# A change to a kernel

A Trainium2 kernel in raw Bass. Each change is traced through the code before it is run; then its result is given, and at the end why.

## The inputs

The reference program's inputs, by name, type and shape:

~~~text
L0_attn_x: float32 [4, 1024, 128]
L0_attn_Wqkv_w: float32 [384, 128]
L0_attn_Wqkv_b: float32 [384]
L0_attn_gn_w: float32 [128]
L0_attn_gn_b: float32 [128]
L0_attn_out_w: float32 [128, 128]
L0_attn_out_b: float32 [128]
L0_ffn_router_w: float32 [16, 128]
L0_ffn_bias: float32 [16]
L0_ffn_gate_w: float32 [16, 128, 128]
L0_ffn_up_w: float32 [16, 128, 128]
L0_ffn_down_w: float32 [16, 128, 128]
L0_ffn_sh_gate_w: float32 [128, 256]
L0_ffn_sh_up_w: float32 [128, 256]
L0_ffn_sh_down_w: float32 [256, 128]
~~~

## The kernel

This version passes the check below. Parts that the changes do not touch are left out, as marked.

~~~python
from contextlib import ExitStack
import concourse.bass as bass
from concourse import mybir
F32 = mybir.dt.float32
F32R = mybir.dt.float32r
U32 = mybir.dt.uint32
ALU = mybir.AluOpType
ACT = mybir.ActivationFunctionType
AX = mybir.AxisListType
P = 128
HEAD = 4
EPS = 1e-5
GROUPS, PER_GROUP = 4, 4
TOP_GROUPS, TOP_K = 2, 4
ROUTED_SCALE = 2.5
SHARED = 2
BLOCK = 512
TILES = BLOCK // P
NEAR_ZERO = 2.0 ** -24
def macaron_kernel(nc, x, Wqkv_w, Wqkv_b, gn_w, gn_b, out_w, out_b, router_w, bias,
                   gate_w, up_w, down_w, sh_gate_w, sh_up_w, sh_down_w, out):
    BATCH, SEQ, D = x.shape
    E = router_w.shape[0]
    UNITS = SHARED + E
    PAIR = 2 * UNITS
    BT = SEQ // P
    NBLK = BATCH * SEQ // BLOCK
# ... lines 28 to 39 stand in the diff
    ATT_OPS = 20
    assert D == P and BT * P == SEQ and NBLK == 2 * BATCH and E == GROUPS * PER_GROUP
    x_v = x.rearrange("b (p j) d -> b p j d", j=BT)
    out_v = out.rearrange("b (p h j) d -> b h p j d", h=2, j=TILES)
    ctx = ExitStack()
    with ctx:
        def sb(name, shape, dt=F32):
            return ctx.enter_context(nc.sbuf_tensor(name, shape, dt))
        def pb(name):
            return ctx.enter_context(nc.psum_tensor(name, [P, 512], F32))
        def sem(name):
            return ctx.enter_context(nc.semaphore(name))
        X = sb("X", [P, BATCH * BT, P])
# ... lines 53 to 58 stand in the diff
        SU = sb("SU", [P, SUS, BLOCK])
        A = sb("A", [P, SLOTS, BLOCK])
        A_hi = sb("A_hi", [P, SLOTS, BLOCK], F32R)
        A_lo = sb("A_lo", [P, SLOTS, BLOCK], F32R)
        CB = sb("CB", [P, E, BLOCK])
# ... lines 64 to 88 left out
        masked = sb("masked", [P, TILES, E])
        top8 = sb("top8", [P, TILES, 8])
        idx8 = sb("idx8", [P, TILES, 8], U32)
        hot = sb("hot", [P, TILES, E, TOP_K])
        emask = sb("emask", [P, TILES, E])
# ... lines 94 to 111 stand in the diff
        Wv_in = sb("Wv_in", [P, P])
        Wo_in = sb("Wo_in", [P, P])
        WkT = sb("WkT", [P, P])
        WvT = sb("WvT", [P, P])
        WoT = sb("WoT", [P, P])
        bk = sb("bk", [P, 1])
        bvb = sb("bvb", [P, P])
        bob = sb("bob", [P, P])
        gw = sb("gw", [P, 1])
        gb = sb("gb", [P, 1])
# ... lines 122 to 127 left out
        XA = sb("XA", [P, BT, P + 1])
        XAT = sb("XAT", [P, BT, P])
# ... lines 130 to 132 left out
        P1 = sb("P1", [P, P])
# ... lines 134 to 136 left out
        Mf = sb("Mf", [P, P])
# ... lines 138 to 148 left out
        gsc1 = sb("gsc1", [P, 1])
        gms = sb("gms", [P, 1])
        gsh = sb("gsh", [P, 1])
# ... lines 152 to 159 stand in the diff
        prepP = pb("prepP")
        backP = pb("backP")
        attP = pb("attP")
        combT = nc.dram_tensor("combT", [STEPS, E, BLOCK], F32, kind="Internal").ap()
        x_first, x_rest = sem("x_first"), sem("x_rest")
        w_in = [sem(f"w_in{i}") for i in range(1 + E // ESEM)]
        router_in, small_in = sem("router_in"), sem("small_in")
        const_seq = sem("const_seq")
        w_hi_done, w_lo_done = sem("w_hi_done"), sem("w_lo_done")
        setup_psum, setup_sb = sem("setup_psum"), sem("setup_sb")
        gate_done, up_done, down_done = sem("gate_done"), sem("up_done"), sem("down_done")
        silu_done, mul_done = sem("silu_done"), sem("mul_done")
        weighted, pool_weighted = sem("weighted"), sem("pool_weighted")
        high_done, low_done = sem("high_done"), sem("low_done")
# ... lines 174 to 184 stand in the diff
        att_pe = sem("att_pe")
        att_act = sem("att_act")
        xa_ready = sem("xa_ready")
        attended = sem("attended")
# ... lines 189 to 196 left out
        def _(sp):
# ... lines 198 to 206 left out
            for g in range(E // ESEM):
                for i, w in enumerate((gate_w, up_w, down_w)):
                    sp.dma_start(W_in[:, SHARED + g * ESEM:SHARED + (g + 1) * ESEM, i, :],
                                 w[g * ESEM:(g + 1) * ESEM].rearrange("e k m -> k e m")
                                 ).then_inc(w_in[1 + g], 16)
                if g == 0:
# ... lines 213 to 229 stand in the diff
                dst = out_v[bass.ds(blk // 2, 1), bass.ds(blk % 2, 1)]
                sp.dma_start(dst.rearrange("b h p j d -> (b h p) j d"),
                             X[:, bass.ds(blk * TILES, TILES), :]).then_inc(stored, 16)
            spread_weights(0, True)
            with sp.Fori(1, NBLK + 1) as t:
# ... lines 235 to 241 left out
        def _(pool):
            def split_low(unit):
                pool.wait_ge(w_hi_done, unit + 1)
                pool.tensor_tensor(W_lo[:, unit, :, :], W_in[:, unit, :, :],
                                   W_hi[:, unit, :, :].bitcast(F32),
                                   ALU.subtract).then_inc(w_lo_done, 1)
            def split_activations(n, slot):
                pool.wait_ge(high_done, n + 1)
                pool.tensor_tensor(A_lo[:, slot, :], A[:, slot, :], A_hi[:, slot, :].bitcast(F32),
                                   ALU.subtract).then_inc(low_done, 1)
            def step_rstd(t):
                pool.wait_ge(stats_seq, 4 * (t + 1))
                pool.tensor_tensor(rstd[:, :], vareps[:, :], half[:, 0:TILES],
# ... lines 255 to 260 stand in the diff
            pool.wait_ge(const_seq, 3)
            pool.affine_select(out=ident[:, :], in_=ident[:, :], compare_op=ALU.not_equal, fill=1.0,
                               base=0, pattern=[[-1, P]], channel_multiplier=1).then_inc(const_seq, 1)
            step_rstd(0)
            pool.memset(before[:, :, :, :], 1.0).then_inc(const_seq, 1)
            pool.memset(XA[:, :, :], 1.0).then_inc(const_seq, 1)
# ... lines 267 to 275 left out
            pool.affine_select(out=heads, in_=heads, compare_op=ALU.is_ge, fill=0.0, base=0,
                               pattern=[[-HEAD, P // HEAD], [0, HEAD]],
                               channel_multiplier=1).then_inc(const_seq, 1)
            pool.wait_ge(const_seq, 11)
            pool.affine_select(out=heads, in_=heads, compare_op=ALU.is_ge, fill=0.0, base=HEAD - 1,
                               pattern=[[HEAD, P // HEAD], [0, HEAD]],
                               channel_multiplier=-1).then_inc(const_seq, 1)
            def pair(p, first, attention, last):
# ... lines 284 to 318 stand in the diff
        @block.tensor
        def _(pe):
            def product(dst, hi_w, lo_w, hi_x, lo_x, start, stop):
                pe.matmul(dst, hi_w, hi_x, start=start, stop=False)
                pe.matmul(dst, lo_w, hi_x, start=False, stop=False)
                return pe.matmul(dst, hi_w, lo_x, start=False, stop=stop)
            def down(n, u, t):
# ... lines 326 to 329 left out
                product(yP[:, :], W_hi[:, w, 2, :], W_lo[:, w, 2, :], A_hi[:, u % SLOTS, :],
                        A_lo[:, u % SLOTS, :], w == 0, w == UNITS - 1).then_inc(down_done, 1)
            def transpose_back(t):
                pe.wait_ge(y_copied, t + 1)
                for j in range(TILES):
# ... lines 335 to 414 stand in the diff
                    if u < PAIR:
                        if first and u < UNITS:
                            pe.wait_ge(w_lo_done, u + 1)
                        if w == 0:
                            pe.wait_ge(xt_lo_ready, t0 + s + 1)
                        for i, (dst, done, left) in enumerate(((gateP[u % 2], gate_done, silu_done),
                                                               (upP[u % 2], up_done, mul_done))):
                            if not (first and u < 2):
                                pe.wait_ge(left, n + u - 1)
                            product(dst[:, :], W_hi[:, w, i, :], W_lo[:, w, i, :], XT_hi[:, s, :],
# ... lines 425 to 439 stand in the diff
                        attention_stage(u, p - ATT0)
            pe.wait_ge(const_seq, IDENT_AT)
# ... lines 442 to 458 stand in the diff
        def _(act):
            def split_high(unit):
                if unit == 0:
                    act.wait_ge(w_in[0], 48)
                if unit >= SHARED and (unit - SHARED) % ESEM == 0:
                    act.wait_ge(w_in[1 + (unit - SHARED) // ESEM], 48)
                act.copy(W_hi[:, unit, :, :], W_in[:, unit, :, :]).then_inc(w_hi_done, 1)
# ... lines 466 to 474 stand in the diff
                ins.then_inc(xn_ready, 1)
            def next_high(t, q):
                act.wait_ge(xt_done, t + 1)
                act.copy(XT_hi[:, q, :], prepP[:, :]).then_inc(xt_hi_ready, 1)
            def route_silu(t):
                act.wait_ge(route_seq, ROUTE_OPS * t + 3)
                act.activation(sil[:, :, :], lg[:, :, :], ACT.Silu).then_inc(silu_route, 1)
            def copy_weights(t):
# ... lines 483 to 511 stand in the diff
                n, t0 = PAIR * p, 2 * p
                for u in range(PAIR + (LAG + 1 if last else 0)):
                    w, s = u % UNITS, u // UNITS
                    if w == LAG and not (first and s == 0):
                        copy_y(t0 + s - 1)
                    if u < PAIR:
                        act.wait_ge(gate_done, n + u + 1)
# ... lines 519 to 526 stand in the diff
                            act.wait_ge(mul_done, n + v + 1)
                        else:
                            act.wait_ge(*weighted_by(t0 + v // UNITS, v % UNITS))
# ... lines 530 to 541 stand in the diff
                        if w == 17:
# ... lines 543 to 576 stand in the diff
        def _(dve):
            def merge_stats(seq, base, halves, nmean_out, var_out, tmp):
                dve.wait_ge(seq, base + 1)
                dve.tensor_tensor(tmp[:, 0, :], halves[:, :, 1], halves[:, :, 4], ALU.add)
                dve.tensor_tensor(tmp[:, 1, :], halves[:, :, 1], halves[:, :, 4], ALU.subtract)
# ... lines 582 to 588 left out
                dve.tensor_tensor(var_out, tmp[:, 3, :], tmp[:, 4, :], ALU.add).then_inc(seq, 1)
            def stats(t, blk):
                for j in range(TILES):
                    ins = dve.bn_stats(bst[:, j, :], X[:, bass.ds(blk * TILES + j, 1), :]
# ... lines 593 to 603 stand in the diff
                if part == 0:
                    dve.wait_ge(logits_done, t + 1)
                    flat = prepP[:, 0:TILES * E]
# ... lines 607 to 677 left out
                if part == 7:
# ... lines 679 to 684 left out
                    dve.tensor_reduce(wsum[:, :], wsel[:, :, :], AX.X, ALU.add).then_inc(norm_seq, 1)
                    dve.wait_ge(norm_seq, 3 * t + 1)
                    dve.tensor_scalar(wsum[:, :], wsum[:, :], 1e-20, None, ALU.add).then_inc(norm_seq, 1)
                    dve.wait_ge(norm_seq, 3 * t + 2)
# ... lines 689 to 695 stand in the diff
                xb = X[:, bass.ds(blk * TILES, TILES), :].rearrange("p j d -> p (j d)")
                dve.scalar_tensor_tensor(xb, backP[:, :], 0.5, xb, ALU.mult,
# ... lines 698 to 721 stand in the diff
                                             ALU.mult, ALU.add)
                    dve.scalar_tensor_tensor(rv[:, :], bvb[:, :], float(SEQ), attP[:, P:2 * P],
# ... lines 724 to 730 stand in the diff
                    dve.wait_ge(att_seq, v + 9)
                    dve.tensor_tensor(Mm[:, :], Mf[:, :], blk1[:, :], ALU.mult).then_inc(att_seq, 1)
                if u == 25:
                    dve.wait_ge(att_pe, 12 * b + 7)
                    dve.wait_ge(att_act, 6 * b + 5)
# ... lines 736 to 742 stand in the diff
                    dve.tensor_copy(gmean[:, :], attP[:, 2 * P:2 * P + 1])
                    dve.tensor_tensor(dev[:, :], chmean[:, :], attP[:, 2 * P:2 * P + 1],
                                      ALU.subtract).then_inc(att_seq, 1)
# ... lines 746 to 756 stand in the diff
                    dve.tensor_tensor(gms[:, :], gmean[:, :], gsc1[:, :], ALU.mult)
                    dve.tensor_scalar(ATs[:, :], AT[:, 0:P], gsc1[:, :], None, ALU.mult).then_inc(att_seq, 1)
                    dve.wait_ge(att_seq, v + 17)
                    dve.tensor_tensor(gsh[:, :], gb[:, :], gms[:, :], ALU.subtract).then_inc(att_seq, 1)
                    dve.wait_ge(att_seq, v + 18)
                    dve.scalar_tensor_tensor(z1[:, :], AT[:, P:P + 1], gsc1[:, :], gsh[:, :],
# ... lines 763 to 792 stand in the diff
                                  ALU.mult).then_inc(weighted, 1)
            def pair(p, first, attention, last):
                n, t0 = PAIR * p, 2 * p
                for u in range(PAIR):
                    w, s = u % UNITS, u // UNITS
                    if w in (13, 14) and not (last and s == 1):
                        dve.wait_ge(route_seq, ROUTE_OPS * (t0 + s + 1) + (21 if w == 13 else 22))
                    if not (first and u == 0):
                        weight(p, u - 1, first)
                    dve.wait_ge(silu_done, n + u + 1)
                    dve.wait_ge(up_done, n + u + 1)
                    if w < SHARED:
                        if not (first and u < SLOTS):
                            dve.wait_ge(low_done, n + u + 1 - SLOTS)
                        dst = A[:, u % SLOTS, :]
                    else:
                        if (w - SUS) in POOL_WEIGHTED:
# ... lines 810 to 816 stand in the diff
                        if w == 0:
                            if first and s == 0:
                                dve.wait_ge(x_rest, 16 * BATCH)
# ... lines 820 to 848 stand in the diff
            residual(STEPS - 1, NBLK - 1)
_INS = ["L0_attn_x", "L0_attn_Wqkv_w", "L0_attn_Wqkv_b", "L0_attn_gn_w", "L0_attn_gn_b",
        "L0_attn_out_w", "L0_attn_out_b", "L0_ffn_router_w", "L0_ffn_bias", "L0_ffn_gate_w",
# ... lines 852 to 871 left out
~~~

## The check

Each version is built for the chip and then run in the instruction-level simulator with its race detector on. The run must end, and the outputs must be finite and agree with the reference within bounds. A version can fail by a data race, a semaphore race, a deadlock, NaN or inf, wrong values, a read of memory that it has not written, or a refusal by the build. The simulator fills memory that was never written with NaN and refuses most reads of bytes that still belong to an earlier tile. The race detector takes semaphore waits and drains, with what follows from them, as order. Queue order serves between TensorE's matmuls and transposes, except in the row-tile case below; on another engine it does not order a compute instruction's write after an earlier compute instruction's read, whatever the distance. It also counts as data races, when nothing orders them, two engines on one PSUM bank and 32-partition quadrant, reads included; two matmuls from different row tiles of one tiling mode into one bank and quadrant; and two Pool instructions in which different Q7 cores both read or both write the same 16 partitions, the cores being counted from each operand's start partition. A wait on an engine's compute instruction covers its earlier compute instructions. Most reads of SBUF or PSUM bytes last written under another tensor's name are refused, padding included.

## Change 1, to the kernel above

~~~diff
--- before.py
+++ after.py
@@ -28,12 +28,14 @@
     STEPS = 2 * NBLK
     PAIRS = STEPS // 2
     LAST = PAIRS - 1
-    ATT0, ATT1 = 1, BATCH + 1
+    ATT0, ATT1 = 2, BATCH + 2
     LAG = 4
     SUS = 3
     SLOTS = 4
     POOL_WEIGHTED = (9, 11, 13, 15)
     ESEM = 4
+    CSEM = 2
+    AHEAD = 8
     ROUTE_OPS = 27
     IDENT_AT = 4
     CONSTS = 12
@@ -53,6 +55,7 @@
         W_in = sb("W_in", [P, UNITS, 3, P])
         W_hi = sb("W_hi", [P, UNITS, 3, P], F32R)
         W_lo = sb("W_lo", [P, UNITS, 3, P], F32R)
+        XT = sb("XT", [P, BLOCK])
         XT_hi = sb("XT_hi", [P, 2, BLOCK], F32R)
         XT_lo = sb("XT_lo", [P, 2, BLOCK], F32R)
         S = sb("S", [P, 2, BLOCK])
@@ -94,18 +97,18 @@
         wsel = sb("wsel", [P, TILES, E])
         wsum = sb("wsum", [P, TILES])
         wrec = sb("wrec", [P, TILES])
-        comb = sb("comb", [P, TILES, E])
-        CT = sb("CT", [E, BLOCK])
+        comb = sb("comb", [P, P])
+        CT = sb("CT", [E * TILES, P])
         ones = sb("ones", [P, P])
         ident = sb("ident", [P, P])
+        warm = sb("warm", [P, 1])
         half = sb("half", [P, BT])
         before = sb("before", [P, TILES, GROUPS, GROUPS])
         enum = sb("enum", [P, TILES, E, TOP_K])
         blk1 = sb("blk1", [P, P])
         blkm = sb("blkm", [P, P])
         R_in = sb("R_in", [E, P])
-        RT_hi = sb("RT_hi", [P, E], F32R)
-        RT_lo = sb("RT_lo", [P, E], F32R)
+        RT = sb("RT", [P, E])
         ebias = sb("ebias", [P, TILES, E])
         Wq = sb("Wq", [P, P + 1])
         Wk_in = sb("Wk_in", [P, P])
@@ -152,8 +155,8 @@
         z1 = sb("z1", [P, 1])
         zb = sb("zb", [P, P])
         ATs = sb("ATs", [P, P])
-        Bm = sb("Bm", [P, P])
-        brow = sb("brow", [P, P])
+        Bm = P1
+        brow = Mf
         gateP = [pb("gateP0"), pb("gateP1")]
         upP = [pb("upP0"), pb("upP1")]
         yP = pb("yP")
@@ -174,11 +177,12 @@
         y_copied, y_back, x_updated = sem("y_copied"), sem("y_back"), sem("x_updated")
         stats_seq, rstd_ready, xn_ready = sem("stats_seq"), sem("rstd_ready"), sem("xn_ready")
         xt_done, xt_hi_ready, xt_lo_ready = sem("xt_done"), sem("xt_hi_ready"), sem("xt_lo_ready")
+        xt_ready = sem("xt_ready")
         logits_done, silu_route, route_seq = sem("logits_done"), sem("silu_route"), sem("route_seq")
         norm_seq = sem("norm_seq")
         z_ready, row_added = sem("z_ready"), sem("row_added")
         ct_done, ct_ready, ct_stored = sem("ct_done"), sem("ct_ready"), sem("ct_stored")
-        cb_in = [sem(f"cb_in{i}") for i in range(E // ESEM)]
+        cb_in = [sem(f"cb_in{i}") for i in range(E // CSEM)]
         stored = sem("stored")
         att_seq = sem("att_seq")
         att_pow = sem("att_pow")
@@ -213,17 +217,28 @@
                     sp.dma_start(X[:, TILES:BT, :], x_v[0][:, TILES:BT, :]).then_inc(x_rest, 16)
             for b in range(1, BATCH):
                 sp.dma_start(X[:, b * BT:(b + 1) * BT, :], x_v[b]).then_inc(x_rest, 16)
+            for dst, src in ((Wq[:, 0:P], Wqkv_w[0:P]),
+                             (Wq[:, P:P + 1], Wqkv_b[0:P].unsqueeze(1)),
+                             (Wk_in[:, :], Wqkv_w[P:2 * P]),
+                             (Wv_in[:, :], Wqkv_w[2 * P:3 * P]),
+                             (Wo_in[:, :], out_w),
+                             (bk[:, :], Wqkv_b[P:2 * P].unsqueeze(1)),
+                             (gw[:, :], gn_w.unsqueeze(1)),
+                             (gb[:, :], gn_b.unsqueeze(1)),
+                             (bvb[:, :], Wqkv_b[2 * P:3 * P].unsqueeze(0).broadcast_to([P, P])),
+                             (bob[:, :], out_b.unsqueeze(0).broadcast_to([P, P]))):
+                sp.dma_start(dst, src).then_inc(small_in, 16)
             def spread_weights(t, first):
                 sp.wait_ge(ct_ready, t + 1)
-                sp.dma_start(combT[bass.ds(t, 1)].rearrange("o e n -> (o e) n"),
+                sp.dma_start(combT[bass.ds(t, 1)].rearrange("o e (j p) -> (o e j) p", p=P),
                              CT[:, :]).then_inc(ct_stored, 16)
                 sp.wait_ge(ct_stored, 16 * (t + 1))
-                for g in range(E // ESEM):
+                for g in range(E // CSEM):
                     if not first:
-                        sp.wait_ge(high_done, UNITS * (t - 1) + SHARED + (g + 1) * ESEM)
-                    src = combT[bass.ds(t, 1), g * ESEM:(g + 1) * ESEM, :]
-                    sp.dma_start(CB[:, g * ESEM:(g + 1) * ESEM, :],
-                                 src.broadcast_to([P, ESEM, BLOCK])).then_inc(cb_in[g], 16)
+                        sp.wait_ge(high_done, UNITS * (t - 1) + SHARED + (g + 1) * CSEM)
+                    src = combT[bass.ds(t, 1), g * CSEM:(g + 1) * CSEM, :]
+                    sp.dma_start(CB[:, g * CSEM:(g + 1) * CSEM, :],
+                                 src.broadcast_to([P, CSEM, BLOCK])).then_inc(cb_in[g], 16)
             def store(t):
                 sp.wait_ge(x_updated, t + 1)
                 blk = t - NBLK
@@ -255,6 +270,11 @@
                                    ALU.pow).then_inc(rstd_ready, 1)
                 pool.wait_ge(rstd_ready, 2 * t + 1)
                 pool.tensor_tensor(shift[:, :], nmean[:, :], rstd[:, :], ALU.mult).then_inc(rstd_ready, 1)
+            def next_low(t, q):
+                pool.wait_ge(xt_ready, t + 1)
+                pool.wait_ge(xt_hi_ready, t + 1)
+                pool.tensor_tensor(XT_lo[:, q, :], XT[:, :], XT_hi[:, q, :].bitcast(F32),
+                                   ALU.subtract).then_inc(xt_lo_ready, 1)
             pool.memset(ident[:, :], 0.0).then_inc(const_seq, 1)
             pool.memset(half[:, :], -0.5).then_inc(const_seq, 1)
             pool.memset(ones[:, :], 1.0).then_inc(const_seq, 1)
@@ -284,35 +304,40 @@
                 n = PAIR * p
                 for u in range(PAIR):
                     w, s = u % UNITS, u // UNITS
-                    if first and u + LAG < UNITS:
-                        split_low(u + LAG)
+                    if first and u + AHEAD < UNITS:
+                        split_low(u + AHEAD)
                     if w in POOL_WEIGHTED:
                         pool.wait_ge(mul_done, n + u + 1)
                         pool.wait_ge(low_done, n + u + 1 - SLOTS)
-                        pool.wait_ge(cb_in[(w - SHARED) // ESEM], 16 * (2 * p + s + 1))
+                        pool.wait_ge(cb_in[(w - SHARED) // CSEM], 16 * (2 * p + s + 1))
                         pool.tensor_tensor(A[:, u % SLOTS, :], SU[:, u % SUS, :], CB[:, w - SHARED, :],
                                            ALU.mult).then_inc(pool_weighted, 1)
                     if w == 1 and not (last and s == 1):
                         step_rstd(2 * p + s + 1)
-                    if attention and u == 10:
+                    if w == 7 and not (last and s == 1):
+                        next_low(2 * p + s + 1, (s + 1) % 2)
+                    if attention and u == 5:
                         pool.wait_ge(att_seq, ATT_OPS * (p - ATT0) + 4)
                         pool.tensor_tensor(arstd[:, :], avar[:, :], half[:, :],
                                            ALU.pow).then_inc(att_pow, 1)
                         pool.wait_ge(att_pow, 3 * (p - ATT0) + 1)
                         pool.tensor_tensor(ashift[:, :], anmean[:, :], arstd[:, :],
                                            ALU.mult).then_inc(att_pow, 1)
-                    if attention and u == 28:
+                    if attention and u == 30:
                         pool.wait_ge(att_seq, ATT_OPS * (p - ATT0) + 15)
                         pool.tensor_tensor(grstd[:, :], gvar[:, :], half[:, 0:1],
                                            ALU.pow).then_inc(att_pow, 1)
                     if not (first and u == 0):
                         split_activations(n + u - 1, (u - 1) % SLOTS)
-            for unit in range(LAG):
+            next_low(0, 0)
+            for unit in range(AHEAD):
                 split_low(unit)
             pair(0, True, False, False)
+            for p in range(1, ATT0):
+                pair(p, False, False, False)
             with pool.Fori(ATT0, ATT1) as p:
                 pair(p, False, True, False)
-            with pool.Fori(ATT1, LAST) as p:
+            for p in range(ATT1, LAST):
                 pair(p, False, False, False)
             pair(LAST, False, False, True)
             split_activations(PAIR * PAIRS - 1, (PAIR - 1) % SLOTS)
@@ -335,80 +360,77 @@
                     mm = pe.transpose(backP[:, j * P:(j + 1) * P], YT[:, j * P:(j + 1) * P], ident[:, :])
                 mm.then_inc(y_back, 1)
             def transpose_next(t):
-                pe.wait_ge(xn_ready, t + 1)
+                pe.wait_ge(xn_ready, 2 * (t + 1))
                 for j in range(TILES):
                     mm = pe.transpose(prepP[:, j * P:(j + 1) * P], XN[:, j, :], ident[:, :])
                 mm.then_inc(xt_done, 1)
-            def logits(t, q):
-                pe.wait_ge(xt_lo_ready, t + 1)
+            def logits(t):
+                pe.wait_ge(xt_hi_ready, t + 1)
+                pe.wait_ge(xt_ready, t + 1)
                 for j in range(TILES):
-                    hi, lo = XT_hi[:, q, j * P:(j + 1) * P], XT_lo[:, q, j * P:(j + 1) * P]
-                    mm = product(prepP[:, j * E:(j + 1) * E], hi, lo, RT_hi[:, :], RT_lo[:, :], True, True)
+                    mm = pe.matmul(prepP[:, j * E:(j + 1) * E], XT[:, j * P:(j + 1) * P], RT[:, :],
+                                   start=True, stop=True)
                 mm.then_inc(logits_done, 1)
             def transpose_weights(t):
                 pe.wait_ge(route_seq, ROUTE_OPS * (t + 1))
-                for j in range(TILES):
-                    mm = pe.transpose(prepP[0:E, j * P:(j + 1) * P], comb[:, j, :], ident[:, :])
-                mm.then_inc(ct_done, 1)
+                pe.transpose(prepP[:, 0:P], comb[:, :], ident[:, :]).then_inc(ct_done, 1)
             def attention_stage(u, b):
                 v = ATT_OPS * b
-                if u in (12, 14):
-                    g = (u - 12) // 2
-                    if g == 0:
-                        pe.wait_ge(xa_ready, b + 1)
-                    else:
-                        pe.wait_ge(att_act, 6 * b + 1)
-                    for j in range(TILES):
-                        mm = pe.transpose(attP[:, j * P:(j + 1) * P], XA[:, g * TILES + j, 0:P], ident[:, :])
-                    mm.then_inc(att_pe, 1)
-                if u == 16:
-                    pe.wait_ge(att_act, 6 * b + 2)
+                if u == 12:
+                    pe.wait_ge(xa_ready, b + 1)
                     for j in range(BT):
                         mm = pe.matmul(attP[:, 0:P + 1], XA[:, j, 0:P], XA[:, j, :],
                                        start=(j == 0), stop=(j == BT - 1))
                     mm.then_inc(att_pe, 1)
-                if u == 18:
-                    pe.wait_ge(att_act, 6 * b + 3)
+                if u in (12, 15):
+                    g = (u - 12) // 3
+                    if g == 0:
+                        pe.wait_ge(x_updated, 2 * (b + ATT0))
+                    else:
+                        pe.wait_ge(att_act, 6 * b + 2)
+                    for j in range(TILES):
+                        mm = pe.transpose(backP[:, j * P:(j + 1) * P], XA[:, g * TILES + j, 0:P], ident[:, :])
+                    mm.then_inc(att_pe, 1)
+                if u == 17:
+                    pe.wait_ge(att_act, 6 * b + 1)
                     pe.wait_ge(att_seq, v + 5)
                     pe.matmul(attP[:, 0:P], GS[:, 0:P], WvT[:, :], start=True, stop=True)
                     pe.matmul(attP[:, P:2 * P], s_row[:, :], WvT[:, :], start=True, stop=True)
                     pe.matmul(attP[:, 2 * P:3 * P], s_row[:, :], ident[:, :],
                               start=True, stop=True).then_inc(att_pe, 1)
-                if u == 20:
+                if u == 19:
                     pe.wait_ge(att_seq, v + 8)
                     pe.matmul(attP[:, 0:P], WkT[:, :], P1[:, :], start=True, stop=True).then_inc(att_pe, 1)
-                if u == 22:
+                if u == 21:
                     pe.wait_ge(att_seq, v + 10)
                     pe.matmul(attP[:, 0:P + 1], Mm[:, :], Wq[:, :], start=True, stop=True)
                     pe.matmul(attP[:, 2 * P:3 * P], Wq[:, 0:P], Mm[:, :],
                               start=True, stop=True).then_inc(att_pe, 1)
-                if u == 24:
+                if u == 23:
                     pe.wait_ge(att_act, 6 * b + 5)
                     pe.matmul(attP[:, 0:P + 1], Am[:, :], Gc[:, :], start=True, stop=True).then_inc(att_pe, 1)
                 if u == 26:
                     pe.wait_ge(att_seq, v + 12)
                     pe.matmul(attP[:, 2 * P:2 * P + 1], blkm[:, :], chmean[:, :],
                               start=True, stop=True).then_inc(att_pe, 1)
-                if u == 27:
+                if u == 28:
                     pe.wait_ge(att_seq, v + 14)
                     pe.matmul(attP[:, 3 * P:3 * P + 1], blkm[:, :], dev2[:, :],
                               start=True, stop=True).then_inc(att_pe, 1)
-                if u == 29:
+                if u == 32:
                     pe.wait_ge(att_seq, v + 19)
                     pe.matmul(attP[:, 0:P], ATs[:, :], WoT[:, :], start=True, stop=True)
                     pe.matmul(attP[:, P:2 * P], zb[:, :], WoT[:, :], start=True, stop=True).then_inc(att_pe, 1)
-                if u in (31, 33):
-                    g = (u - 31) // 2
-                    if g == 0:
-                        pe.wait_ge(att_act, 6 * b + 6)
-                        pe.wait_ge(att_seq, v + 20)
-                    else:
-                        pe.wait_ge(attended, 2 * b + 1)
-                    for j in range(TILES):
-                        mm = pe.matmul(attP[:, j * P:(j + 1) * P], XAT[:, g * TILES + j, :], Bm[:, :],
-                                       start=True, stop=True)
-                    mm.then_inc(att_pe, 1)
-            def pair(p, first, attention, last):
+                if u == 34:
+                    pe.wait_ge(att_act, 6 * b + 6)
+                    pe.wait_ge(att_seq, v + 20)
+                    pe.wait_ge(x_updated, 2 * (b + ATT0) + 1)
+                    for g, bank in enumerate((attP, backP)):
+                        for j in range(TILES):
+                            mm = pe.matmul(bank[:, j * P:(j + 1) * P], XAT[:, g * TILES + j, :], Bm[:, :],
+                                           start=True, stop=True)
+                        mm.then_inc(att_pe, 1)
+            def pair(p, first, attention, last, after=False):
                 n, t0 = PAIR * p, 2 * p
                 for u in range(PAIR + (LAG if last else 0)):
                     w, s = u % UNITS, u // UNITS
@@ -425,15 +447,19 @@
                                     XT_lo[:, s, :], True, True).then_inc(done, 1)
                     if not (first and u < LAG):
                         down(n, u - LAG, t0 + (u - LAG) // UNITS)
-                    if w == 5 and not (first and s == 0):
+                    if w == 6 and not (first and s == 0):
+                        if attention and s == 1:
+                            pe.wait_ge(att_act, 6 * (p - ATT0) + 3)
+                        if s == 0 and after:
+                            pe.wait_ge(attended, 2 * (p - ATT0 + 1))
                         transpose_back(t0 + s - 1)
-                    if first and u == 2:
+                    if first and u == 1:
                         transpose_weights(0)
                     if not (last and s >= 1):
-                        if w == 4:
+                        if w == 5:
                             transpose_next(t0 + s + 1)
                         if w == 7:
-                            logits(t0 + s + 1, (s + 1) % 2)
+                            logits(t0 + s + 1)
                         if w == 16:
                             transpose_weights(t0 + s + 1)
                     if attention:
@@ -442,17 +468,19 @@
             pe.wait_ge(router_in, 32)
             pe.transpose(attP[:, 3 * P:3 * P + E], R_in[:, :], ident[0:E, 0:E]).then_inc(setup_psum, 1)
             transpose_next(0)
-            pe.wait_ge(setup_sb, 2)
-            logits(0, 0)
+            pe.wait_ge(setup_sb, 1)
+            logits(0)
             pe.wait_ge(small_in, 16 * 10)
             for i, w in enumerate((Wk_in, Wv_in, Wo_in)):
                 mm = pe.transpose(attP[:, i * P:(i + 1) * P], w[:, :], ident[:, :])
             mm.then_inc(setup_psum, 1)
             pair(0, True, False, False)
+            for p in range(1, ATT0):
+                pair(p, False, False, False)
             with pe.Fori(ATT0, ATT1) as p:
-                pair(p, False, True, False)
-            with pe.Fori(ATT1, LAST) as p:
-                pair(p, False, False, False)
+                pair(p, False, True, False, True)
+            for p in range(ATT1, LAST):
+                pair(p, False, False, False, p == ATT1)
             pair(LAST, False, False, True)
             transpose_back(STEPS - 1)
         @block.scalar
@@ -466,9 +494,9 @@
             def copy_y(t):
                 act.wait_ge(down_done, UNITS * (t + 1))
                 act.copy(YT[:, :], yP[:, :]).then_inc(y_copied, 1)
-            def normalise(t, blk):
+            def normalise(t, blk, half_of):
                 act.wait_ge(rstd_ready, 2 * (t + 1))
-                for j in range(TILES):
+                for j in range(2 * half_of, 2 * half_of + 2):
                     ins = act.activation(XN[:, j, :], X[:, bass.ds(blk * TILES + j, 1), :]
                                          .rearrange("p o d -> p (o d)"), ACT.Identity,
                                          scale=rstd[:, j:j + 1], bias=shift[:, j:j + 1])
@@ -483,29 +511,29 @@
                 act.wait_ge(ct_done, t + 1)
                 if not (isinstance(t, int) and t == 0):
                     act.wait_ge(ct_stored, 16 * t)
-                act.copy(CT[:, :], prepP[0:E, :]).then_inc(ct_ready, 1)
+                act.copy(CT[:, :], prepP[0:E * TILES, 0:P]).then_inc(ct_ready, 1)
             def attention_stage(u, b):
-                if u in (11, 12):
-                    if u == 11:
+                if 7 <= u < 11:
+                    if u == 7:
                         act.wait_ge(att_pow, 3 * b + 2)
-                    for j in range(TILES * (u - 11), TILES * (u - 10)):
+                    for j in range(2 * (u - 7), 2 * (u - 6)):
                         ins = act.activation(XA[:, j, 0:P], X[:, bass.ds(b * BT + j, 1), :]
                                              .rearrange("p o d -> p (o d)"), ACT.Identity,
                                              scale=arstd[:, j:j + 1], bias=ashift[:, j:j + 1])
-                    if u == 12:
+                    if u == 10:
                         ins.then_inc(xa_ready, 1)
-                if u in (13, 15):
-                    g = (u - 13) // 2
-                    act.wait_ge(att_pe, 12 * b + 1 + g)
-                    act.copy(XAT[:, g * TILES:(g + 1) * TILES, :], attP[:, :]).then_inc(att_act, 1)
-                if u == 17:
-                    act.wait_ge(att_pe, 12 * b + 3)
+                if u == 13:
+                    act.wait_ge(att_pe, 12 * b + 1)
                     act.copy(GS[:, :], attP[:, 0:P + 1]).then_inc(att_act, 1)
-                if u == 23:
+                if u in (13, 16):
+                    g = (u - 13) // 3
+                    act.wait_ge(att_pe, 12 * b + 2 + g)
+                    act.copy(XAT[:, g * TILES:(g + 1) * TILES, :], backP[:, :]).then_inc(att_act, 1)
+                if u == 22:
                     act.wait_ge(att_pe, 12 * b + 6)
                     act.copy(AT[:, :], attP[:, 0:P + 1]).then_inc(att_act, 1)
                     act.copy(Am[:, :], attP[:, 2 * P:3 * P]).then_inc(att_act, 1)
-                if u == 30:
+                if u == 33:
                     act.wait_ge(att_pe, 12 * b + 10)
                     act.copy(Bm[:, :], attP[:, 0:P]).then_inc(att_act, 1)
             def pair(p, first, attention, last):
@@ -519,8 +547,10 @@
                         if not (first and u < 2):
                             act.wait_ge(mul_done, n + u - 1)
                         act.activation(S[:, u % 2, :], gateP[u % 2][:, :], ACT.Silu).then_inc(silu_done, 1)
-                    if first and u + LAG < UNITS:
-                        split_high(u + LAG)
+                    if first and u == 1:
+                        copy_weights(0)
+                    if first and u + AHEAD < UNITS:
+                        split_high(u + AHEAD)
                     if u <= PAIR and not (first and u == 0):
                         v = u - 1
                         if v % UNITS < SHARED:
@@ -530,12 +560,10 @@
                         if not (first and v < SLOTS):
                             act.wait_ge(down_done, n + v + 1 - SLOTS)
                         act.copy(A_hi[:, v % SLOTS, :], A[:, v % SLOTS, :]).then_inc(high_done, 1)
-                    if first and u == 2:
-                        copy_weights(0)
                     if not (last and s >= 1):
-                        if w == 2:
-                            normalise(t0 + s + 1, 2 * ((p + s) % BATCH) + (1 - s))
-                        if w == 5:
+                        if w in (2, 3):
+                            normalise(t0 + s + 1, 2 * ((p + s) % BATCH) + (1 - s), w - 2)
+                        if w == 6:
                             next_high(t0 + s + 1, (s + 1) % 2)
                         if w == 9:
                             route_silu(t0 + s + 1)
@@ -543,34 +571,28 @@
                             copy_weights(t0 + s + 1)
                     if attention:
                         attention_stage(u, p - ATT0)
-            for dst, src in ((Wq[:, 0:P], Wqkv_w[0:P]),
-                             (Wq[:, P:P + 1], Wqkv_b[0:P].unsqueeze(1)),
-                             (Wk_in[:, :], Wqkv_w[P:2 * P]),
-                             (Wv_in[:, :], Wqkv_w[2 * P:3 * P]),
-                             (Wo_in[:, :], out_w),
-                             (bk[:, :], Wqkv_b[P:2 * P].unsqueeze(1)),
-                             (gw[:, :], gn_w.unsqueeze(1)),
-                             (gb[:, :], gn_b.unsqueeze(1)),
-                             (bvb[:, :], Wqkv_b[2 * P:3 * P].unsqueeze(0).broadcast_to([P, P])),
-                             (bob[:, :], out_b.unsqueeze(0).broadcast_to([P, P]))):
-                act.dma_start(dst, src).then_inc(small_in, 16)
-            normalise(0, 0)
+            act.wait_ge(const_seq, 2)
+            act.activation(warm[:, :], half[:, 0:1], ACT.Silu)
+            normalise(0, 0, 0)
+            normalise(0, 0, 1)
             next_high(0, 0)
             act.wait_ge(setup_psum, 1)
-            act.copy(RT_hi[:, :], attP[:, 3 * P:3 * P + E]).then_inc(setup_sb, 1)
+            act.copy(RT[:, :], attP[:, 3 * P:3 * P + E]).then_inc(setup_sb, 1)
             for unit in range(SHARED):
+                split_high(unit)
+            route_silu(0)
+            for unit in range(SHARED, AHEAD):
                 split_high(unit)
             act.wait_ge(setup_psum, 2)
             act.copy(WkT[:, :], attP[:, 0:P]).then_inc(setup_sb, 1)
             act.copy(WvT[:, :], attP[:, P:2 * P]).then_inc(setup_sb, 1)
             act.copy(WoT[:, :], attP[:, 2 * P:3 * P]).then_inc(setup_sb, 1)
-            route_silu(0)
-            for unit in range(SHARED, LAG):
-                split_high(unit)
             pair(0, True, False, False)
+            for p in range(1, ATT0):
+                pair(p, False, False, False)
             with act.Fori(ATT0, ATT1) as p:
                 pair(p, False, True, False)
-            with act.Fori(ATT1, LAST) as p:
+            for p in range(ATT1, LAST):
                 pair(p, False, False, False)
             pair(LAST, False, False, True)
         @block.vector
@@ -593,11 +615,13 @@
                                        .rearrange("p o d -> p (o d)"))
                 ins.then_inc(stats_seq, 1)
                 merge_stats(stats_seq, 4 * t, bst, nmean[:, :], vareps[:, :], parts)
-            def next_low(t, q):
-                dve.wait_ge(xt_hi_ready, t + 1)
-                dve.tensor_tensor(XT_lo[:, q, :], prepP[:, :], XT_hi[:, q, :].bitcast(F32),
-                                  ALU.subtract).then_inc(xt_lo_ready, 1)
+            def next_full(t):
+                dve.wait_ge(xt_done, t + 1)
+                if not (isinstance(t, int) and t == 0):
+                    dve.wait_ge(xt_lo_ready, t)
+                dve.tensor_copy(XT[:, :], prepP[:, :]).then_inc(xt_ready, 1)
             G16 = TILES * GROUPS
+            comb_v = comb[:, 0:E * TILES].rearrange("p (e j) -> p j e", j=TILES)
             def route(t, part):
                 base = ROUTE_OPS * t
                 sel4 = sel[:, :, :].rearrange("p t (g i) -> p (t g) i", i=PER_GROUP)
@@ -689,7 +713,7 @@
                     dve.reciprocal(wrec[:, :], wsum[:, :]).then_inc(norm_seq, 1)
                     dve.wait_ge(norm_seq, 3 * t + 3)
                     rec = wrec[:, :].unsqueeze(2).broadcast_to([P, TILES, E])
-                    dve.scalar_tensor_tensor(comb[:, :, :], wsel[:, :, :], ROUTED_SCALE, rec,
+                    dve.scalar_tensor_tensor(comb_v, wsel[:, :, :], ROUTED_SCALE, rec,
                                              ALU.mult, ALU.mult).then_inc(route_seq, 1)
             def residual(t, blk):
                 dve.wait_ge(y_back, t + 1)
@@ -698,24 +722,24 @@
                                          ALU.add).then_inc(x_updated, 1)
             def attention_stage(u, b):
                 v = ATT_OPS * b
-                if 6 < u <= 9 or u == 10:
-                    j0 = 2 * (u - 7)
-                    if u == 7:
+                if 1 <= u <= 4:
+                    j0 = 2 * (u - 1)
+                    if u == 1:
                         dve.wait_ge(x_updated, 2 * b + 2)
                     for j in (j0, j0 + 1):
                         ins = dve.bn_stats(ast[:, j, :], X[:, bass.ds(b * BT + j, 1), :]
                                            .rearrange("p o d -> p (o d)"))
-                    if u == 10:
+                    if u == 4:
                         ins.then_inc(att_seq, 1)
                         merge_stats(att_seq, v, ast, anmean[:, :], avar[:, :], aparts)
-                if u == 17:
-                    dve.wait_ge(att_act, 6 * b + 3)
+                if u == 16:
+                    dve.wait_ge(att_act, 6 * b + 1)
                     dve.tensor_scalar(s_row[:, :], ones[:, :], GS[:, P:P + 1], None,
                                       ALU.mult).then_inc(att_seq, 1)
                     dve.tensor_scalar(Gc[:, P:P + 1], GS[:, P:P + 1], 1.0 / SEQ, None, ALU.mult)
                     dve.tensor_scalar(nmu[:, :], GS[:, P:P + 1], -1.0 / SEQ / SEQ, None, ALU.mult)
                     dve.tensor_scalar(Gn[:, :], GS[:, 0:P], 1.0 / SEQ, None, ALU.mult).then_inc(att_seq, 1)
-                if u == 19:
+                if u == 18:
                     dve.wait_ge(att_pe, 12 * b + 4)
                     dve.wait_ge(att_seq, v + 6)
                     dve.scalar_tensor_tensor(P1[:, :], bvb[:, :], GS[:, P:P + 1], attP[:, 0:P],
@@ -724,7 +748,7 @@
                                              ALU.mult, ALU.add).then_inc(att_seq, 1)
                     dve.scalar_tensor_tensor(Gc[:, 0:P], attP[:, 2 * P:3 * P], nmu[:, :], Gn[:, :],
                                              ALU.mult, ALU.add).then_inc(att_seq, 1)
-                if u == 21:
+                if u == 20:
                     dve.wait_ge(att_pe, 12 * b + 5)
                     dve.scalar_tensor_tensor(Mf[:, :], rv[:, :], bk[:, :], attP[:, 0:P],
                                              ALU.mult, ALU.add).then_inc(att_seq, 1)
@@ -736,7 +760,7 @@
                     dve.tensor_tensor(quad[:, :], attP[:, 0:P], AT[:, 0:P], ALU.mult).then_inc(att_seq, 1)
                     dve.tensor_tensor(chmean[:, :], attP[:, P:P + 1], AT[:, P:P + 1],
                                       ALU.add).then_inc(att_seq, 1)
-                if u == 26:
+                if u == 27:
                     dve.wait_ge(att_seq, v + 12)
                     dve.tensor_reduce(chvar[:, :], quad[:, :], AX.X, ALU.add)
                     dve.wait_ge(att_pe, 12 * b + 8)
@@ -746,11 +770,11 @@
                     dve.wait_ge(att_seq, v + 13)
                     dve.scalar_tensor_tensor(dev2[:, :], dev[:, :], dev[:, :], chvar[:, :],
                                              ALU.mult, ALU.add).then_inc(att_seq, 1)
-                if u == 27:
+                if u == 29:
                     dve.wait_ge(att_pe, 12 * b + 9)
                     dve.tensor_scalar(gvar[:, :], attP[:, 3 * P:3 * P + 1], EPS, None,
                                       ALU.add).then_inc(att_seq, 1)
-                if u == 28:
+                if u == 31:
                     dve.wait_ge(att_pow, 3 * b + 3)
                     dve.tensor_tensor(gsc1[:, :], grstd[:, :], gw[:, :], ALU.mult).then_inc(att_seq, 1)
                     dve.wait_ge(att_seq, v + 16)
@@ -763,30 +787,30 @@
                                              ALU.mult, ALU.add).then_inc(z_ready, 1)
                     dve.wait_ge(z_ready, b + 1)
                     dve.tensor_scalar(zb[:, :], ones[:, :], z1[:, :], None, ALU.mult).then_inc(att_seq, 1)
-                if u == 30:
+                if u == 33:
                     dve.wait_ge(att_pe, 12 * b + 10)
                     dve.wait_ge(att_act, 6 * b + 6)
                     dve.tensor_tensor(brow[:, :], attP[:, P:2 * P], bob[:, :], ALU.add).then_inc(att_seq, 1)
-                if u in (31, 33):
-                    g = (u - 31) // 2
-                    xb = X[:, bass.ds(b * BT + g * TILES, TILES), :]
+                if u == 34:
                     dve.wait_ge(att_seq, v + 20)
-                    dve.tensor_tensor(xb, xb, brow[:, :].unsqueeze(1).broadcast_to([P, TILES, P]),
-                                      ALU.add).then_inc(row_added, 1)
-                if u in (32, 34):
-                    g = (u - 32) // 2
-                    xb = X[:, bass.ds(b * BT + g * TILES, TILES), :].rearrange("p j d -> p (j d)")
-                    dve.wait_ge(att_pe, 12 * b + 11 + g)
-                    dve.wait_ge(row_added, 2 * b + 1 + g)
-                    dve.tensor_tensor(xb, attP[:, :], xb, ALU.add).then_inc(attended, 1)
+                    for g in range(BT // TILES):
+                        xb = X[:, bass.ds(b * BT + g * TILES, TILES), :]
+                        dve.tensor_tensor(xb, xb, brow[:, :].unsqueeze(1).broadcast_to([P, TILES, P]),
+                                          ALU.add).then_inc(row_added, 1)
+                if u == 35:
+                    for g, bank in enumerate((attP, backP)):
+                        xb = X[:, bass.ds(b * BT + g * TILES, TILES), :].rearrange("p j d -> p (j d)")
+                        dve.wait_ge(att_pe, 12 * b + 11 + g)
+                        dve.wait_ge(row_added, 2 * b + 1 + g)
+                        dve.tensor_tensor(xb, bank[:, :], xb, ALU.add).then_inc(attended, 1)
             def weight(p, u, first):
                 n, w, s = PAIR * p, u % UNITS, u // UNITS
                 if w < SHARED or w in POOL_WEIGHTED:
                     return
                 e = w - SHARED
                 dve.wait_ge(mul_done, n + u + 1)
-                if e % ESEM == 0 or w - 1 in POOL_WEIGHTED:
-                    dve.wait_ge(cb_in[e // ESEM], 16 * (2 * p + s + 1))
+                if e % CSEM == 0 or w - 1 in POOL_WEIGHTED:
+                    dve.wait_ge(cb_in[e // CSEM], 16 * (2 * p + s + 1))
                 if not (first and u < SLOTS):
                     dve.wait_ge(low_done, n + u + 1 - SLOTS)
                 dve.tensor_tensor(A[:, u % SLOTS, :], SU[:, u % SUS, :], CB[:, e, :],
@@ -810,7 +834,7 @@
                             dve.wait_ge(*weighted_by(t0 + s, w - SUS))
                         dst = SU[:, u % SUS, :]
                     dve.tensor_tensor(dst, upP[u % 2][:, :], S[:, u % 2, :], ALU.mult).then_inc(mul_done, 1)
-                    if w == 6 and not (first and s == 0):
+                    if w == 7 and not (first and s == 0):
                         residual(t0 + s - 1, 2 * ((p - 1 + s) % BATCH) + (1 - s))
                     if not (last and s == 1):
                         t, blk = t0 + s + 1, 2 * ((p + s) % BATCH) + (1 - s)
@@ -820,29 +844,29 @@
                             if not first:
                                 dve.wait_ge(mul_done, n)
                             stats(t, blk)
-                        if w == 5:
-                            next_low(t, (s + 1) % 2)
+                        if w == 6:
+                            next_full(t)
                         if 8 <= w < 16:
                             route(t, w - 8)
                     if attention:
                         attention_stage(u, p - ATT0)
+            dve.memset(comb[:, :], 0.0)
             dve.wait_ge(x_first, 16)
             stats(0, 0)
-            dve.wait_ge(setup_sb, 1)
-            dve.tensor_tensor(RT_lo[:, :], attP[:, 3 * P:3 * P + E], RT_hi[:, :].bitcast(F32),
-                              ALU.subtract).then_inc(setup_sb, 1)
-            next_low(0, 0)
+            next_full(0)
             dve.wait_ge(router_in, 32)
             dve.wait_ge(const_seq, CONSTS)
-            dve.tensor_scalar(blkm[:, :], blk1[:, :], 1.0 / HEAD, None, ALU.mult)
+            dve.tensor_scalar(blkm[:, :], blk1[:, :], 1.0 / HEAD, None, ALU.mult).then_inc(attended, 2)
             for part in range(8):
                 if part in (5, 6):
                     dve.wait_ge(route_seq, 21 if part == 5 else 22)
                 route(0, part)
             pair(0, True, False, False)
+            for p in range(1, ATT0):
+                pair(p, False, False, False)
             with dve.Fori(ATT0, ATT1) as p:
                 pair(p, False, True, False)
-            with dve.Fori(ATT1, LAST) as p:
+            for p in range(ATT1, LAST):
                 pair(p, False, False, False)
             pair(LAST, False, False, True)
             weight(LAST, PAIR - 1, False)
~~~

### Trace

1. Hunks in diff order.
   - ATT0/ATT1 become 2 and BATCH+2. CSEM=2 and AHEAD=8 are added.
   - SBUF: XT and warm are new, comb becomes [P,128], CT [64,128], and RT_hi/RT_lo become one RT. Bm is P1 and brow is Mf.
   - Semaphores: xt_ready is new, and cb_in grows to 8.
   - SP takes the ten small loads. spread_weights goes in groups of 2 through a (j p) view.
   - Pool gets next_low and AHEAD, and attention moves to u=5 and u=30.
   - PE: the logits read XT and RT in fp32, there is one weight transpose, attention uses attP and backP, and transpose_back moves to w=6.
   - ACT: normalise is split in halves, the attention slots move, and a warm activation is added.
   - DVE: next_full replaces next_low, residual moves to w=7, the attention slots move, a comb memset is added and attended starts at 2.

2. Space. XT adds 2048 B and warm 4. CT goes from 2048 to 512, comb from 256 to 512, Bm and brow save 1024, RT saves 64. The net is 2048+4-1536+256-1024-64 = -316 B per partition, so no growth.

3. Aliases. P1 is read by PE at u=19. ACT writes Bm at u=33 after att_pe 12b+10, which follows that read in PE order. The next DVE write of P1 waits for att_pe 12(b+1)+4, past the u=34 matmuls that read Bm. Mf is read into Mm (att_seq v+10), and brow is written after att_pe 12b+10, whose chain includes `pe.wait_ge(att_seq, v + 10)`. The brow reads are covered by the row_added waits at u=35. The Python objects are the same, so the tensor name is the same.

4. att_pe counts. PE gives +1 and +2 at u=12, +3 at 15, +4 at 17, +5 at 19, +6 at 21, +7 at 23, +8 at 26, +9 at 28, +10 at 32, +11 and +12 at 34. ACT waits +1, +2 (u=13), +3 (16), +6 (22), +10 (33). DVE waits +4 (18), +5 (20), +7 (25), +8 (27), +9 (29), +10 (33), +11 and +12 (35). Every wait names its producer.

5. att_act: GS 6b+1, XAT 6b+2 and 6b+3, AT 6b+4, Am 6b+5, Bm 6b+6. PE at u=17 waits 6b+1, at u=15 6b+2, at u=23 6b+5, at u=34 6b+6. These agree. att_seq runs +4 (u=4), +5/+6 (16), +7/+8 (18), +9/+10 (20), +11/+12 (25), +13/+14 (27), +15 (29), +16 to +19 (31), +20 (33), as waited for.

6. Is there a deadlock in the new slots? ACT u=7 needs Pool u=5, which needs DVE u=4. DVE u=31 needs Pool u=30, which needs DVE u=29. PE u=34 needs ACT u=33 and DVE u=33, both of which need PE u=32. Each edge points at an earlier slot, or at the same slot's already issued work. No cycle appears on the printed lines.

7. backP sharing. Pair p, u=6: transpose_back writes it. DVE reads it at u=7, giving x_updated 2p. PE at u=12 waits `x_updated, 2 * (b + ATT0)`, which is 2p. ACT reads at u=13 and u=16. PE at u=24 waits att_act 6b+3. DVE reads at u=25, giving 2p+1, and PE u=34 waits for that. DVE reads at u=35. The next pair's u=6 waits attended: with the initial 2 this is 2 for p=2, 4 for p=3, and 2(BATCH+1) at ATT1. ACT and DVE never overlap on this bank.

8. Weight path. comb is wholly memset, then comb_v fills columns e*4+j. One transpose makes row e*4+j, and CT's 64 rows match `(o e j) p`. The pad columns 64 to 127 are zero, so nothing unwritten is read.

9. prepP, the bank of the activation transpose. transpose_next ends with `mm.then_inc(xt_done, 1)`. ACT has `act.wait_ge(xt_done, t + 1)` then `act.copy(XT_hi[:, q, :], prepP[:, :])`. DVE now has `dve.wait_ge(xt_done, t + 1)` then `dve.tensor_copy(XT[:, :], prepP[:, :])`. The question is whether anything puts these two reads in order. The removed next_low had `dve.wait_ge(xt_hi_ready, t + 1)`, which placed DVE after ACT's copy, and that wait went away with it. The replacement's other wait, `xt_lo_ready, t`, concerns the previous step and protects XT against Pool's read.

10. First trip, t=0. ACT runs normalise halves, then next_high(0,0) on xt_done >= 1. DVE runs stats(0,0), then next_full(0) on xt_done >= 1 alone, the xt_lo_ready wait being skipped for t=0. The same increment releases both, and both read all 512 columns on all 128 partitions of prepP. ACT's copy waits on nothing from DVE after xt_done, and DVE's copy waits on nothing from ACT after xn_ready, which precedes the copy.

11. Steady trip, w=6. ACT in iteration u does silu(u), A_hi(u-1), next_high. DVE does weight(u-1), waits silu_done n+u+1, multiplies, then next_full. silu_done is raised before next_high and so does not cover it. A_hi(u-1) waits at most for DVE's weight(u-1), which precedes next_full. The reads are unordered there too, on every step.

12. Does it matter that both are reads? The check counts two engines on one PSUM bank and quadrant when nothing orders them, reads included. The Trainium skill's PSUM page says that ScalarE reading together with VectorE on one bank × quadrant raises PSUM_COLLISION, and that colliding readers mostly get wrong data. So this is a conflict and not a harmless shared read.

13. Later users of prepP. logits waits xt_hi_ready and xt_ready, so the PE overwrite follows both reads. Pool's next_low waits on both and reads SBUF only. XT is rewritten only after xt_lo_ready t, and logits(t-1) was consumed earlier through logits_done in route. These close, but they only join the two readers afterwards.

14. The finding is a missing order between ACT's and DVE's reads of prepP, from the very first step on every schedule. No build refusal was found that would come before it: fp32 matmul into PSUM, fp32 copies and the 64-partition CT are ordinary operands. Counters, aliases and backP close. The forecast is that the race detector reports a PSUM bank conflict on prepP between ACT's copy into XT_hi and DVE's copy into XT.

Verdict before the run: it fails with a data race (chance of passing: 4 in 100).

### Result

The version failed with a data race.

~~~text
PsumBankConflict: PSUM bank conflict (core 0): Activation READ(prepP) and the earlier DVE READ(prepP) both use PSUM bank 5, partitions 0-31, and nothing orders them: the earlier instruction is DVE instruction #13 and engine Activation is only synchronized with DVE instructions through #12.
Prior Instruction I-5266 : DVE TensorCopy wait:S[xt_done]>=1 out=[dt.float32@XT_set:[[512, 128], [1, 512]]] in=[dt.float32@prepP_set:[[512, 128], [1, 512]]]  update:S[xt_ready]++1
Current Instruction I-3631 : ACT TensorCopy wait:S[xt_done]>=1 out=[dt.float32r@XT_hi_set:[[1024, 128], [1, 512]]] in=[dt.float32@prepP_set:[[512, 128], [1, 512]]]  update:S[xt_hi_ready]++1
~~~

## Trying a fix

Steps 9 to 11 found this: both copies wait `S[xt_done]>=1`, and Activation is synchronized with DVE only through #12, while DVE's read of prepP in bank 5 is #13. `next_full` needs `xt_hi_ready`, as the removed `next_low` had; ACT's copy then precedes DVE's on every step.

~~~diff
--- before.py
+++ after.py
@@ -617,5 +617,5 @@
                 merge_stats(stats_seq, 4 * t, bst, nmean[:, :], vareps[:, :], parts)
             def next_full(t):
-                dve.wait_ge(xt_done, t + 1)
+                dve.wait_ge(xt_hi_ready, t + 1)
                 if not (isinstance(t, int) and t == 0):
                     dve.wait_ge(xt_lo_ready, t)
~~~

The increment of `xt_hi_ready` comes on completion of ACT's prepP copy, itself behind `xt_done`, so the new wait covers both the transpose and the reader. No count changes. At w=6 ACT needs only DVE's earlier `weight(u - 1)`, so no cycle forms; step 0 has none either. The attP and backP readers appear ordered. The risk is a fault that the early stop hid, perhaps in left-out lines. Chance of passing: 85 in 100.

The patched version passed the check.

The run confirms the missing order as the fault, and no second one showed; the patched version was not run on a chip. The patch cures it, keeps the rest of the change and gives up only the overlap of the two copies. Ordering ACT after DVE would also remove this conflict. The forecast's "ACT needs only DVE's earlier `weight(u - 1)`" leaves out `act.wait_ge(mul_done, n + u - 1)`, which waits for an earlier DVE multiply; that multiply precedes `weight(u - 1)` in DVE's order, so it forms no cycle either.

## Why change 1 failed

The check counts two engines on one PSUM bank and quadrant as a conflict when nothing orders them, reads included; the Trainium skill's PSUM page likewise says to semaphore-guard PSUM by bank × quadrant. Before the change, `next_low` read prepP only after `dve.wait_ge(xt_hi_ready, t + 1)`, so ACT's copy came first.

A run on a chip can go wrong: that page measures ScalarE and VectorE reads colliding with an error status and mostly wrong data. This kernel was not run on one.

The trace in hindsight. Steps 9 and 10 decided the case and hold. Step 11's claim that later steps are unordered too was not run in the failing version, since the check stopped at the first conflict; the printed waits support it. Step 5's `att_seq` count up to +4 rests partly on left-out lines of `merge_stats`; its later counts are printed. The other doubts closed in steps 3 to 8 (aliases, counters, slots, backP, comb) are settled for the simulator by the patched version, which leaves those lines alone. No second fault was named, and none showed.

To carry over. When a wait is removed along with a function that read a PSUM bank, list every engine that still accesses that bank and check that semaphores, directly or through other waits, order each pair of accesses by different engines that share a 32-partition quadrant. Two such reads released by the same increment, with nothing else to order them, conflict even though neither writes.
